# A change to a kernel

A Trainium2 kernel in raw Bass. Each change is traced through the code before it is run; then its result is given, and at the end why.

## The inputs

From the reference program:

~~~python
kernel_name = 'mk_flamingo_gated_d1_seqx_r4_4faa87'
~~~

The reference program's inputs, by name, type and shape:

~~~text
x: float32 [8, 512, 256]
ctx_1024: float32 [8, 512, 256]
g_xattn: float32 [1]
g_ffn: float32 [1]
L0_xattn_wq: float32 [256, 256]
L0_xattn_bq: float32 [256]
L0_xattn_wk: float32 [256, 256]
L0_xattn_bk: float32 [256]
L0_xattn_wv: float32 [256, 256]
L0_xattn_bv: float32 [256]
L0_xattn_wo: float32 [256, 256]
L0_xattn_bo: float32 [256]
L0_xattn_pos_bias: float32 [512, 512]
L0_xattn_gamma: float32 [256]
L0_xattn_beta: float32 [256]
L0_xattn_w1: float32 [256, 1024]
L0_xattn_b1: float32 [1024]
L0_xattn_w2: float32 [1024, 256]
L0_xattn_b2: float32 [256]
L0_ffn_W_r: float32 [256, 256]
L0_ffn_W_k: float32 [256, 256]
L0_ffn_W_v: float32 [256, 256]
L0_ffn_mu_r: float32 [256]
L0_ffn_mu_k: float32 [256]
~~~

## The kernel

This version passes the check below. Parts that the changes do not touch are left out, as marked.

~~~python
from contextlib import ExitStack
import concourse.bass as bass
from concourse import mybir
F32 = mybir.dt.float32
F32R = mybir.dt.float32r
ALU = mybir.AluOpType
ACT = mybir.ActivationFunctionType
AX_X = mybir.AxisListType.X
P = 128
BATCH = 8
T = 512
D = 256
H = 1024
BAND = 64
EPS = 1e-5
TT = T // P
DC = D // P
HC = H // P
NQ = HC // 2
PAIR = 1024
HD = 6
WIN = 2 * P
FAR = 64 + TT
# ... lines 24 to 29 stand in the diff
NVEC = C_GF + 1
def window(j):
    return min(max(j * P - BAND, 0), T - WIN)
def flamingo_gated_block(nc, A_x, A_ctx, A_vec, A_rows, A_far, A_pos, A_wk, A_wq, A_wv, A_wo,
                         A_w1, A_w2, A_fk, A_fr, A_fv, out):
    ctx = ExitStack()
    with ctx:
        def sb(name, cols, dt=F32):
# ... lines 38 to 40 left out
        ident = sb("ident", P)
        vec = sb("vec", NVEC)
        neg_bq = sb("neg_bq", DC)
        gates = sb("gates", 3)
        b1 = sb("b1", HC)
        neg_b1 = sb("neg_b1", HC)
        gamma_t = sb("gamma_t", D)
        beta_t = sb("beta_t", D)
        bo_rows = sb("bo_rows", D)
        gamma_rows = sb("gamma_rows", D)
        bias_rows = sb("bias_rows", D)
        bv_rows = sb("bv_rows", D)
        minus_half, minus_one, eps_col = sb("minus_half", TT), sb("minus_one", TT), sb("eps_col", TT)
        unit_cols = [PAIR] * (NU - 1) + [DC * D]
# ... lines 55 to 58 left out
        tile_rows = sb("tile_rows", TT * FAR, F32R)
        far_c = sb("far_c", T, F32R)
        c_col = sb("c_col", TT)
        sums_r = [sb(f"sums_r{part}", D, F32R) for part in range(2)]
# ... lines 63 to 65 left out
        emb = [sb(f"emb{p}", TT * D) for p in range(2)]
        norm = sb("norm", TT * D)
        emb_hi, emb_lo = sb("emb_hi", DC * T, F32R), sb("emb_lo", DC * T, F32R)
# ... lines 69 to 71 left out
        ek_hi, ek_lo = sb("ek_hi", TT * D, F32R), sb("ek_lo", TT * D, F32R)
        y_hi, y_lo = ek_hi, ek_lo
        ev_hi, ev_lo = sb("ev_hi", TT * D, F32R), sb("ev_lo", TT * D, F32R)
        sq_hi, sq_lo = ev_hi, ev_lo
        res = sb("res", TT * D)
        val = res
        a_rows = [sb(f"a_rows{p}", TT * D) for p in range(2)]
# ... lines 79 to 82 left out
        x_beta = sb("x_beta", TT * D)
        x1 = sb("x1", TT * D)
        xn_t = sb("xn_t", DC * (T + 1))
        x_in = sb("x_in", TT * D)
# ... lines 87 to 89 left out
        far_in = xr[:, 0:2 * TT * FAR]
        xr_hi, xr_lo = hid_hi[0], hid_lo[0]
        out_sb = sb("out_sb", TT * D)
        stage = [hid[0], hid[1], x1, out_sb]
        UNIT_STAGE = [0, 1, 0, 1, 2, 3, 2, 3]
        KINDS = ("head", "mid", "ff", "fin")
# ... lines 96 to 104 left out
        def bank(pair, b=0, n=512):
            o = pair * PAIR + 512 * b
            return ps[:, o:o + n]
# ... lines 108 to 111 left out
        vec_landed, rows_landed, far_landed = sem("vec_landed"), sem("rows_landed"), sem("far_landed")
        tile_rows_done, c_col_done, far_masked, far_turned = (sem("tile_rows_done"), sem("c_col_done"),
                                                              sem("far_masked"), sem("far_turned"))
# ... lines 115 to 121 left out
        w_lo_done = [sem(f"w_lo_done{u}") for u in range(NU)]
# ... lines 123 to 130 left out
        norm_done = {k: sem(f"norm_{k}_done") for k in ("head", "mid", "fin")}
        emb_bo_done, ff_sum_done = sem("emb_bo_done"), sem("ff_sum_done")
        a_scaled_done, a_rows_done = sem("a_scaled_done"), sem("a_rows_done")
        emb_done, emb_turned, emb_hi_done, emb_lo_done = (sem("emb_done"), sem("emb_turned"), sem("emb_hi_done"),
                                                          sem("emb_lo_done"))
        k_done, kmax_done, kbias_done = sem("k_done"), sem("kmax_done"), sem("kbias_done")
        ek_done, v_done, q_done, val_done, exp_q_done = (sem("ek_done"), sem("v_done"), sem("q_done"), sem("val_done"),
                                                         sem("exp_q_done"))
        ek_turned, ek_hi_done, ek_lo_done = sem("ek_turned"), sem("ek_hi_done"), sem("ek_lo_done")
        ev_done, ev_hi_done, ev_lo_done = sem("ev_done"), sem("ev_hi_done"), sem("ev_lo_done")
        den_done, num_done, den_read, recip_done = sem("den_done"), sem("num_done"), sem("den_read"), sem("recip_done")
# ... lines 142 to 146 left out
        beta_w1_done, b1_done = sem("beta_w1_done"), sem("b1_done")
# ... lines 148 to 168 left out
        def tile(ap, a, n=D):
            return ap[:, a * n:(a + 1) * n]
        def low(eng, dst, src, hi, ready, count, done):
            eng.wait_ge(ready, count)
            eng.tensor_tensor(dst, src, f32(hi), ALU.subtract).then_inc(done, 1)
# ... lines 174 to 177 left out
        def y_low(eng, n):
            low(eng, y_lo, y, y_hi, y_hi_done, n + 1, y_lo_done)
        def sq_low(eng, n):
            low(eng, sq_lo, xk, sq_hi, sq_hi_done, n + 1, sq_lo_done)
        def make_emb(eng, n, p):
            eng.wait_ge(ctx_landed, 16 * (n + 1))
            eng.wait_ge(norm_done["head"], TT * (n + 1))
            eng.tensor_tensor(emb[p], x_in, emb[p], ALU.add).then_inc(emb_done, 1)
# ... lines 186 to 212 left out
        HP = [0, 2, 0, 1]
# ... lines 214 to 216 left out
        W1_UNITS = (2, 3)
# ... lines 218 to 233 left out
        def _(sp):
            def batch_dma(sb_tile, dram, n):
                return sb_tile.rearrange("p (b a d) -> p b a d", b=1, a=TT), rows_of(dram, n)
            def load_x(n):
                after(sp, emb_done, n)
                sp.dma_start(*batch_dma(x_in, A_x, n)).then_inc(x_landed, 16)
# ... lines 240 to 252 left out
            sp.dma_start(vec, A_vec).then_inc(vec_landed, 16)
            load_x(1)
            load_ctx(1, 1)
            sp.dma_start(far_in, A_far).then_inc(far_landed, 16)
            for k, row in ((4, bv_rows), (2, bo_rows), (0, gamma_t), (0, gamma_rows), (1, beta_t), (3, bias_rows)):
                sp.dma_start(row, A_rows[:, k * D:(k + 1) * D]).then_inc(rows_landed, 16)
            for u in (2, 3):
                sp.wait_ge(w_lo_done[u - 2], 1)
# ... lines 261 to 266 left out
            for u in (6, 7):
                sp.wait_ge(w_lo_done[u - 2], 1)
# ... lines 269 to 286 left out
        def _(pool):
            def stats(kind, n):
# ... lines 289 to 292 left out
                pool.tensor_tensor(nm[kind], mvs[:, 0], minus_one, ALU.mult).then_inc(ve_done[kind], 1)
# ... lines 294 to 300 left out
                pool.tensor_tensor(nmr[kind], nm[kind], rs[kind], ALU.mult).then_inc(nmr_done[kind], 1)
            def with_row(dst, src, row, op, done):
                r = row.rearrange("p (o d) -> p o d", o=1).to_broadcast([P, TT, D])
# ... lines 304 to 307 left out
            def scale_a(n, p):
# ... lines 309 to 311 left out
                with_row(a_rows[p], norm, gamma_rows, ALU.mult, a_scaled_done)
# ... lines 313 to 315 left out
            def unit_low(u):
                pool.wait_ge(w_hi_done, u + 1)
                pool.tensor_tensor(w_lo[u], stage[UNIT_STAGE[u]], f32(w_hi[u]), ALU.subtract).then_inc(w_lo_done[u], 1)
            def emb_plus_bo(n, p):
                pool.wait_ge(emb_turned, n + 1)
                pool.wait_ge(rows_landed, 16 * 6)
                add_row(emb[p], bo_rows, emb_bo_done)
# ... lines 323 to 326 left out
            def ev_low(n):
                low(pool, ev_lo, val, ev_hi, ev_hi_done, n + 1, ev_lo_done)
            pool.memset(ident, 0.0).then_inc(ident_set, 1)
            pool.wait_ge(ident_set, 1)
            pool.affine_select(out=ident, in_=ident, compare_op=ALU.not_equal, fill=1.0, base=0,
# ... lines 332 to 336 left out
            stats("head", 0)
            for u in range(2):
                v = stage[2 + u].rearrange("p (a j) -> p a j", a=2)
                pool.wait_ge(pos_landed[u], 16)
                pool.affine_select(out=v, in_=v, compare_op=ALU.is_gt, fill=0.0, base=BAND + 2 * u * P,
                                   pattern=[[P, 2], [-1, T]], channel_multiplier=1).then_inc(pos_masked, 1)
                pool.wait_ge(pos_masked, 2 * u + 1)
# ... lines 344 to 360 stand in the diff
                ev_low(i)
                if has(a):
                    delta_of(pool, a)
                    xk_low(pool, a)
                    xr_low(pool, a)
                if has(d):
                    emb_plus_bo(d, 1 - p)
                y_low(pool, i)
                if has(e):
                    stats("head", e)
# ... lines 371 to 389 left out
            pool.tensor_tensor(xk, xk, xk, ALU.mult).then_inc(sq_done, 1)
            stats("fin", b)
        @block.vector
        def _(dve):
            def row_stats(kind, n, src, between=None):
# ... lines 395 to 397 left out
                if between is not None:
# ... lines 399 to 406 left out
            def head_stats(n):
                dve.wait_ge(x_landed, 16 * (n + 1))
                row_stats("head", n, x_in)
            def emb_low(n):
                dve.wait_ge(emb_hi_done, n + 1)
                dve.tensor_tensor(emb_lo, pair(0), f32(emb_hi), ALU.subtract).then_inc(emb_lo_done, 1)
            def key_max(n, src=1):
                dve.wait_ge(k_done, n + 1)
                after(dve, kbias_done, DC * n)
                dve.tensor_reduce(neg_kmax, pair(src).rearrange("p (c t) -> p c t", c=DC), AX_X, ALU.max, negate=True
                                  ).then_inc(kmax_done, 1)
                dve.wait_ge(kmax_done, n + 1)
                after(dve, ek_done, DC * n)
                for c in range(DC):
                    bk = vec[:, C_BK + c:C_BK + c + 1]
                    dve.tensor_scalar(kbias[:, c:c + 1], neg_kmax[:, c:c + 1], bk, bk, ALU.subtract, ALU.add
                                      ).then_inc(kbias_done, 1)
            def pos_max(u):
                dve.wait_ge(pos_masked, 2 * u + 2)
                dve.tensor_reduce(pos_nmax[:, 2 * u:2 * u + 2], stage[2 + u].rearrange("p (a j) -> p a j", a=2), AX_X,
                                  ALU.max, negate=True).then_inc(pos_max_done, 1)
            def keep_values(n, src=1):
                dve.wait_ge(v_done, n + 1)
                after(dve, scaled_done, TT * (n - 1))
                after(dve, norm_done["mid"], TT * n)
                if n == 0:
                    dve.wait_ge(rows_landed, 16 * 6)
                bv = bv_rows.rearrange("p (o d) -> p o d", o=1).to_broadcast([P, TT, D])
                dve.tensor_tensor(val.rearrange("p (a d) -> p a d", a=TT), pair(src).rearrange("p (a d) -> p a d", a=TT),
                                  bv, ALU.add).then_inc(val_done, 1)
            def sum_keys(n):
                after(dve, ek_rows_done, n)
                for c in range(DC):
                    dve.wait_ge(ek_done, DC * n + c + 1)
                    dve.tensor_reduce(tile(ek_sums, c, TT), tile(ek_t, c, T).rearrange("p (j t) -> p j t", j=TT), AX_X,
                                      ALU.add).then_inc(ek_summed, 1)
                dve.wait_ge(ek_summed, DC * (n + 1))
                after(dve, sums_done, 2 * n)
                dve.tensor_copy(ek_rows.rearrange("p (c k r) -> p c k r", c=DC, k=3)[:, :, :, 0:TT],
                                ek_sums.rearrange("p (c k j) -> p c k j", c=DC, k=1).to_broadcast([P, DC, 3, TT])
                                ).then_inc(ek_rows_done, 1)
# ... lines 448 to 450 left out
            def weigh_values(n):
                dve.wait_ge(val_done, n + 1)
                dve.tensor_tensor(val, pair(0), val, ALU.mult).then_inc(ev_done, 1)
            def unit_low(u):
                dve.wait_ge(w_hi_done, u + 1)
                n = unit_cols[u]
                raw, hi, lo = stage[UNIT_STAGE[u]][:, :n], f32(w_hi[u])[:, :n], w_lo[u][:, :n]
                if u in W1_UNITS:
                    k = u - W1_UNITS[0]
                    dve.scalar_tensor_tensor(out=lo, in0=raw, scalar=vec[:, C_GAMMA + k:C_GAMMA + k + 1], in1=hi,
                                             op0=ALU.mult, op1=ALU.subtract).then_inc(w_lo_done[u], 1)
                else:
                    dve.tensor_tensor(lo, raw, hi, ALU.subtract).then_inc(w_lo_done[u], 1)
            def sums_low(n, part):
                dve.wait_ge(sums_hi_done, 2 * n + part + 1)
                r = sums_r[part]
                dve.tensor_tensor(r[64:FAR], bank(2, part, D)[64:FAR], f32(r)[64:FAR], ALU.subtract).then_inc(sums_lo_done, 1)
            def recip(n, c):
                dve.wait_ge(den_done, DC * n + c + 1)
                dve.wait_ge(exp_q_done, DC * n + c + 1)
                if c == 0:
                    dve.wait_ge(ek_turned, n + 1)
                dve.scalar_tensor_tensor(out=tile(y, c, T), in0=tile(gate_q, c, T), scalar=1.0, in1=bank(1, c),
                                         op0=ALU.add, op1=ALU.mult).then_inc(den_read, 1)
                dve.wait_ge(den_read, DC * n + c + 1)
                dve.reciprocal(tile(y, c, T), tile(y, c, T)).then_inc(recip_done, 1)
            def make_y(n):
                for c in range(DC):
                    dve.wait_ge(num_done, DC * n + c + 1)
                    dve.wait_ge(recip_done, DC * n + c + 1)
                    dve.tensor_tensor(tile(y, c, T), bank(2, c), tile(y, c, T), ALU.mult).then_inc(y_done, 1)
            def scale_ff(n):
# ... lines 483 to 487 left out
                for a in range(TT):
                    dve.scalar_tensor_tensor(out=tile(x1_of(n), a), in0=tile(res, a), scalar=mv["ff"][:, 2 * a:2 * a + 1],
                                             in1=gamma_t, op0=ALU.subtract, op1=ALU.mult).then_inc(scaled_done, 1)
            def finish_x1(n):
                dve.wait_ge(rs_done["ff"], n + 1)
                dve.wait_ge(x_beta_done, n + 1)
                for a in range(TT):
                    dve.wait_ge(scaled_done, TT * n + a + 1)
                    dve.scalar_tensor_tensor(out=tile(x1_of(n), a), in0=tile(x1_of(n), a), scalar=rs["ff"][:, a:a + 1],
                                             in1=tile(x_beta, a), op0=ALU.mult, op1=ALU.add).then_inc(x1_done, 1)
# ... lines 498 to 510 left out
            def normalise_tiles(kind, src, tiles):
                dst = x_in if kind == "head" else norm
                for a in tiles:
                    dve.tensor_scalar(tile(dst, a), tile(src, a), rs[kind][:, a:a + 1], nmr[kind][:, a:a + 1],
                                      ALU.mult, ALU.add).then_inc(norm_done[kind], 1)
# ... lines 516 to 524 left out
            def mixed(n, dst, mu, done, chunks):
                for c in chunks:
                    dve.wait_ge(delta_done, DC * n + c + 1)
                    dve.scalar_tensor_tensor(out=tile(dst, c, T), in0=tile(delta_buf(n), c, T), scalar=vec[:, mu + c:mu + c + 1],
                                             in1=xn_t[:, c * (T + 1):c * (T + 1) + T], op0=ALU.mult, op1=ALU.add
# ... lines 530 to 534 left out
            def square(n):
                dve.wait_ge(relu_k_done, n + 1)
                dve.tensor_tensor(xk, xk, pair(key_pair(n)), ALU.mult).then_inc(sq_done, 1)
            def gate_ffn(n, parts=1, h=0):
# ... lines 539 to 542 left out
                dve.scalar_tensor_tensor(out=part(out_of(n)), in0=part(xr_of(n)), scalar=1.0, in1=part(pair(0)),
                                         op0=ALU.add, op1=ALU.mult).then_inc(gated_done, 1)
            def make_out(n, parts=1, h=0):
# ... lines 546 to 548 left out
                dve.scalar_tensor_tensor(out=part(out_of(n)), in0=part(out_of(n)), scalar=gates[:, 1:2],
                                         in1=part(x1_of(n)), op0=ALU.mult, op1=ALU.add).then_inc(out_done, 1)
            def attention_sum(n, p):
# ... lines 552 to 554 left out
                dve.wait_ge(ev_lo_done, n + 1)
# ... lines 556 to 558 left out
            def first_attention_sum():
                dve.wait_ge(emb_bo_done, 1)
                dve.wait_ge(ev_lo_done, 1)
                for h in range(2):
                    dve.wait_ge(*((wo_half_done, 1) if h == 0 else (wo_done, 1)))
                    dve.tensor_tensor(tile(res, h, 2 * D), bank(2, h), tile(emb[0], h, 2 * D), ALU.add
# ... lines 565 to 572 left out
            def a_low(n):
                dve.wait_ge(a_hi_done, DC * (n + 1))
                dve.tensor_tensor(a_lo, pair(2), f32(a_hi), ALU.subtract).then_inc(a_lo_done, 1)
            def make_b1():
                dve.wait_ge(beta_w1_done, 1)
                dve.tensor_tensor(b1, bank(3, 0, HC), vec[:, C_B1:C_B1 + HC], ALU.add).then_inc(b1_done, 1)
                dve.wait_ge(b1_done, 1)
                dve.tensor_scalar(neg_b1, b1, -1.0, None, ALU.mult).then_inc(neg_b1_done, 1)
            def hidden_low(n, q):
                j = NQ * n + q
                after(dve, w2_done, j - 1)
                for b in range(2):
                    m = 2 * q + b
                    dve.wait_ge(hid_shifted, 2 * j + b + 1)
                    dve.scalar_tensor_tensor(out=tile(hid_lo[q % 2], b, T), in0=bank(HP[q], b), scalar=neg_b1[:, m:m + 1],
                                             in1=tile(hid[q % 2], b, T), op0=ALU.max, op1=ALU.subtract
                                             ).then_inc(hid_lo_done, 1)
            dve.memset(ek_rows, 0.0).then_inc(const_set, 1)
            dve.memset(xn_t[:, 0:1], 0.0).then_inc(const_set, 1)
            dve.memset(xn_t[:, T + 1:T + 2], 0.0).then_inc(const_set, 1)
            head_stats(0)
            dve.wait_ge(nmr_done["head"], 1)
            normalise_tiles("head", x_in, range(TT - FIRST_DVE, TT))
            dve.wait_ge(ctx_landed, 16)
            dve.wait_ge(norm_done["head"], TT)
            for h in range(2):
                v = tile(emb[0], h, 2 * D)
# ... lines 600 to 611 stand in the diff
                dve.wait_ge(ew_hi_done, j // 2 * 2 + 2)
                dve.tensor_tensor(tile(ew_lo, j, WIN), ew_window(j), f32(tile(ew_hi, j, WIN)), ALU.subtract
                                  ).then_inc(ew_lo_done, 1)
            keys_low(0)
            dve.wait_ge(far_hi_done, 1)
            dve.tensor_tensor(far_c[32:64], bank(1, 1)[32:64], f32(far_c)[32:64], ALU.subtract).then_inc(far_lo_done, 1)
            keep_values(0, 3)
            sums_low(0, 0)
            weigh_values(0)
            recip(0, 0)
# ... lines 622 to 646 stand in the diff
            def step(i, p):
                a, b, d, e = i - 2, i - 1, i + 1, i + 2
                sums_low(i, 0)
                recip(i, 0)
                sums_low(i, 1)
                if has(a):
                    mix_k(a)
                if has(d):
                    emb_low(d)
# ... lines 656 to 661 left out
                if has(d):
                    key_max(d)
                if i == 1:
                    unit_low(6)
                    unit_low(7)
                if has(e):
                    head_stats(e)
                hidden_low(b, 2)
                if has(d):
                    sum_keys(d)
                attention_sum(i, p)
                hidden_low(b, 3)
# ... lines 674 to 679 left out
                ff_stats(b, lambda: a_low(i))
# ... lines 681 to 683 left out
                hidden_low(i, 0)
                hidden_low(i, 1)
                normalise_fin(b)
                if has(d):
                    keep_values(d)
# ... lines 689 to 692 left out
            hidden_low(b, 2)
# ... lines 694 to 696 left out
            hidden_low(b, 3)
# ... lines 698 to 720 left out
        def _(act):
            def normalise_tile(kind, src, a):
                act.activation(tile(x_in if kind == "head" else norm, a), tile(src, a), ACT.Identity, bias=nmr[kind][:, a:a + 1],
                               scale=rs[kind][:, a:a + 1]).then_inc(norm_done[kind], 1)
            def normalise(kind, n, src):
                if kind == "head":
                    after(act, emb_done, n)
                elif kind == "mid":
                    after(act, fin_turned, DC * (n - 1))
                else:
                    act.wait_ge(mid_turned, most(n + 2, BATCH))
                    act.wait_ge(a_scaled_done, most(n + 2, BATCH))
                act.wait_ge(nmr_done[kind], n + 1)
                for a in range(FIN_DVE if kind == "fin" else 0, TT - FIRST_DVE if kind == "mid" else TT):
                    normalise_tile(kind, src, a)
            def unit_high(u):
                act.wait_ge(unit_landed[u], unit_count(u))
                n = unit_cols[u]
                if u in W1_UNITS:
                    k = u - W1_UNITS[0]
                    act.activation(w_hi[u][:, :n], stage[UNIT_STAGE[u]][:, :n], ACT.Identity,
                                   scale=vec[:, C_GAMMA + k:C_GAMMA + k + 1]).then_inc(w_hi_done, 1)
                else:
                    act.activation(w_hi[u][:, :n], stage[UNIT_STAGE[u]][:, :n], ACT.Copy).then_inc(w_hi_done, 1)
            def emb_high(n):
                act.wait_ge(emb_turned, n + 1)
                act.activation(emb_hi, pair(0), ACT.Copy).then_inc(emb_hi_done, 1)
            def exp_keys(n, src=1):
                act.wait_ge(kbias_done, DC * (n + 1))
                after(act, y_lo_done, n)
                for c in range(DC):
                    act.activation(tile(ek_t, c, T), bank(src, c), ACT.Exp, bias=kbias[:, c:c + 1]).then_inc(ek_done, 1)
            def exp_q(n, src=1):
                act.wait_ge(q_done, n + 1)
                after(act, den_read, DC * n)
                for c in range(DC):
                    act.activation(tile(gate_q, c, T), bank(src, c), ACT.Exp, bias=neg_bq[:, c:c + 1], scale=-1.0
                                   ).then_inc(exp_q_done, 1)
# ... lines 759 to 762 left out
            def sums_high(n, part):
# ... lines 764 to 766 left out
                act.activation(sums_r[part][0:FAR], bank(2, part, D)[0:FAR], ACT.Copy).then_inc(sums_hi_done, 1)
            def ev_high(n):
                act.wait_ge(ev_done, n + 1)
                after(act, fv_done, n - 2)
                act.activation(ev_hi, val, ACT.Copy).then_inc(ev_hi_done, 1)
            def turned_copy(n):
                after(act, xr_done, DC * n)
                for c in range(DC):
                    o = c * (T + 1) + 1
                    act.wait_ge(fin_turned, DC * n + c + 1)
                    act.activation(xn_t[:, o:o + T], bank(2, c), ACT.Copy).then_inc(xn_t_done, 1)
# ... lines 778 to 788 left out
            def tanh_r(n):
                act.wait_ge(fr_done, n + 1)
                act.activation(xr_of(n), pair(2), ACT.Tanh, scale=0.5).then_inc(tanh_r_done, 1)
            def square_high(n):
                act.wait_ge(sq_done, n + 1)
                act.wait_ge(num_done, most(DC * (n + 3), DC * BATCH))
# ... lines 795 to 798 left out
            def a_high(n):
                after(act, w1_done, NQ * n)
                act.wait_ge(mid_turned, n + 1)
                for c in range(DC):
                    act.activation(tile(a_hi, c, T), bank(2, c), ACT.Copy).then_inc(a_hi_done, 1)
            def hidden_high(n, q):
# ... lines 805 to 809 left out
                for b in range(2):
                    m = 2 * q + b
                    act.activation(tile(hid_hi[q % 2], b, T), bank(HP[q], b), ACT.Relu,
                                   bias=b1[:, m:m + 1]).then_inc(hid_hi_done, 1)
                after(act, hid_lo_done, 2 * (j - 1))
                for b in range(2):
                    m = 2 * q + b
                    act.wait_ge(hid_hi_done, 2 * j + b + 1)
                    act.activation(tile(hid[q % 2], b, T), f32(tile(hid_hi[q % 2], b, T)), ACT.Identity,
                                   bias=neg_b1[:, m:m + 1]).then_inc(hid_shifted, 1)
            act.wait_ge(ident_set, 2)
            act.activation(c_col, ident[:, 0:TT], ACT.Tanh).then_inc(c_col_done, 1)
            act.wait_ge(x_landed, 16)
            for u in range(2):
                act.dma_start(stage[2 + u].rearrange("p (a j) -> p a j", a=2),
                              A_pos.rearrange("(a p) j -> p a j", p=P)[:, 2 * u:2 * u + 2]).then_inc(pos_landed[u], 16)
            load_unit(act, 1)
            act.wait_ge(nmr_done["head"], 1)
            for a in range(TT - FIRST_DVE):
                normalise_tile("head", x_in, a)
            unit_high(0)
            emb_high(0)
            act.wait_ge(vec_landed, 16)
            act.activation(neg_bq, vec[:, C_BQ:C_BQ + DC], ACT.Copy, scale=-1.0).then_inc(act_const, 1)
            act.activation(gates[:, 0:1], vec[:, C_GX:C_GX + 1], ACT.Tanh).then_inc(act_const, 1)
            act.activation(gates[:, 2:3], vec[:, C_GF:C_GF + 1], ACT.Tanh).then_inc(act_const, 1)
            for u in range(2):
                act.wait_ge(pos_max_done, u + 1)
                for a in range(2):
                    v = tile(stage[2 + u], a, T)
# ... lines 840 to 855 stand in the diff
            ek_high(0)
            act.wait_ge(far_turned, 1)
            act.activation(far_c[0:FAR], bank(1, 1)[0:FAR], ACT.Copy).then_inc(far_hi_done, 1)
            normalise("head", 1, x_in)
            sums_high(0, 0)
            act.activation(tile_rows, far_in[:, 0:TT * FAR], ACT.Copy).then_inc(tile_rows_done, 1)
            ev_high(0)
            act.wait_ge(v_done, 1)
            emb_high(1)
            act.activation(xk, pair(0), ACT.Copy).then_inc(emb_raw_done, 1)
            sums_high(0, 1)
            unit_high(2)
            unit_high(3)
            unit_high(4)
# ... lines 870 to 881 stand in the diff
            def step(i, p):
                a, b, d, e = i - 2, i - 1, i + 1, i + 2
                if has(d):
                    after(act, v_done, d)
                    emb_high(d)
                sums_high(i, 1)
                if i == 1:
# ... lines 889 to 898 left out
                if has(d):
                    exp_keys(d)
                hidden_high(b, 2)
                if has(e):
                    normalise("head", e, x_in)
                hidden_high(b, 3)
                normalise("mid", i, res)
                a_high(i)
                if has(d):
                    exp_q(d)
                hidden_high(i, 0)
                hidden_high(i, 1)
                normalise("fin", b, x1)
# ... lines 912 to 929 left out
            normalise("fin", b, x1_of(b))
# ... lines 931 to 937 left out
        def _(pe):
            def mm(o, s, m, start, stop):
                return pe.matmul(o, s, m, start=start, stop=stop, skip_group_check=True)
            def turn(dst, src, done, by_chunk=False):
                for c in range(DC):
                    for a in range(TT):
                        last = pe.transpose(bank(dst, c)[:, a * P:(a + 1) * P],
                                            src[:, D * a + c * P:D * a + (c + 1) * P], ident)
                    if by_chunk or c == DC - 1:
                        last.then_inc(done, 1)
            def turn_back(dst, src, done):
                for a in range(TT):
                    for c in range(DC):
                        last = pe.transpose(tile(pair(dst), a)[:, c * P:(c + 1) * P],
                                            src[:, T * c + a * P:T * c + (a + 1) * P], ident)
                last.then_inc(done, 1)
            def unit(u, k):
                return w_hi[u][:, 512 * k:512 * (k + 1)], w_lo[u][:, 512 * k:512 * (k + 1)]
            def channels_out(dst, w, act_hi, act_lo, lo_ready, lo_count, done, hi_ready=None, hi_count=0):
                hi, lo = w
# ... lines 958 to 965 left out
                for c in range(DC):
                    for k in range(DC):
                        last = mm(bank(dst, c), hi[:, D * k + c * P:D * k + (c + 1) * P], tile(act_lo, k, T),
                                  False, k == DC - 1)
                last.then_inc(done, 1)
            def rows_out(dst, w, act_hi, act_lo, lo_ready, lo_count, done, half_done=None, between=None):
                hi, lo = w
# ... lines 973 to 979 left out
                def low_part(tiles):
                    for a in tiles:
                        o = tile(pair(dst), a)
                        for k in range(DC):
                            s = act_lo[:, T * k + a * P:T * k + (a + 1) * P]
                            last = mm(o, s, tile(hi, k), False, a % 2 == 1 and k == DC - 1)
# ... lines 986 to 1000 left out
            def turn_emb(n, p):
                pe.wait_ge(emb_done, n + 1)
                after(pe, ev_done, n)
                turn(0, emb[p], emb_turned)
            def keys(n, dst=1):
                pe.wait_ge(emb_hi_done, n + 1)
                if dst == 1:
                    after(pe, den_read, DC * n)
                channels_out(dst, unit(0, 0), emb_hi, emb_lo, emb_lo_done, n + 1, k_done)
            def queries(n, dst=1, keys_in=1):
                if keys_in != 1:
                    pe.wait_ge(den_read, DC * n)
                elif dst == 1:
                    pe.wait_ge(ek_done, DC * (n + 1))
                    relus_read(NQ * (n - 1))
                channels_out(dst, unit(0, 1), emb_hi, emb_lo, emb_lo_done, n + 1, q_done)
            def values(n, dst=1):
                if dst == 1:
                    pe.wait_ge(exp_q_done, DC * (n + 1))
                rows_out(dst, unit(1, 0), emb_hi, emb_lo, emb_lo_done, n + 1, v_done)
            def turn_keys(n):
                pe.wait_ge(emb_lo_done, n + 1)
                relus_read(NQ * (n - 1) + 1)
                turn_back(0, ek_t, ek_turned)
            def near(dst, c, part, ew, first=False):
                for j in range(TT):
                    o = bank(dst, c)[:, window(j):window(j) + WIN]
                    for w in ew:
                        mm(o, part[:, D * j + c * P:D * j + (c + 1) * P], tile(w, j, WIN),
                           first and j == 0 and w is ew[0], False)
            def weigh(n, part, dst, hi, lo, lo_ready, done, between=None):
                near(dst, 0, hi, (ew_hi, ew_lo), True)
                if part == 0:
                    pe.wait_ge(lo_ready, n + 1)
                    near(dst, 0, lo, (ew_hi,))
                    after(pe, xn_t_done, DC * (n - 1))
                    relus_read(NQ * (n - 1) + 2)
                    pe.wait_ge(ek_rows_done, n + 1)
                    for c in range(DC):
                        last = pe.transpose(bank(2, 0)[0:FAR, c * P:(c + 1) * P], ek_rows[:, 96 * c:96 * c + FAR], ident)
                else:
                    o = bank(2, 1, D)[0:FAR]
                    for p in (hi, lo):
                        if p is lo:
                            pe.wait_ge(lo_ready, n + 1)
                        for j in range(TT):
                            last = mm(o, tile(tile_rows, j, FAR), tile(p, j), p is hi and j == 0, p is lo and j == TT - 1)
                last.then_inc(sums_done, 1)
                if part == 1:
                    near(dst, 0, lo, (ew_hi,))
                    if between is not None:
                        between()
                    pe.wait_ge(sums_lo_done, 2 * n + 2)
                near(dst, 1, hi, (ew_hi, ew_lo), True)
                near(dst, 1, lo, (ew_hi,))
                pe.wait_ge(sums_hi_done, 2 * n + part + 1)
                pe.wait_ge(sums_lo_done, 2 * n + part + 1)
                for c in range(DC):
                    mm(bank(dst, c), sums_r[part][0:FAR, c * P:(c + 1) * P], far_c[0:FAR], False, True).then_inc(done, 1)
            def weigh_first():
                pe.wait_ge(ew_lo_done, TT)
                pe.wait_ge(ek_rows_done, 1)
                for c in range(DC):
                    last = pe.transpose(bank(2, 0)[0:FAR, c * P:(c + 1) * P], ek_rows[:, 96 * c:96 * c + FAR], ident)
                last.then_inc(sums_done, 1)
                pe.wait_ge(ek_hi_done, 1)
                for c in range(DC):
                    near(1, c, ek_hi, (ew_hi, ew_lo), True)
                    pe.wait_ge(ek_lo_done, 1)
                    if c == 0:
                        pe.wait_ge(far_lo_done, 1)
# ... lines 1072 to 1085 stand in the diff
                        pe.wait_ge(a_hi_done, hi_count + k + 1)
                    for b in range(2):
                        m = 2 * q + b
                        for w in (w_hi, w_lo):
                            mm(bank(HP[q], b), w[2 + k][:, m * P:(m + 1) * P], tile(a_hi, k, T), k == 0 and w is w_hi, False)
                pe.wait_ge(a_lo_done, n + 1)
                for b in range(2):
                    m = 2 * q + b
                    for k in range(DC):
                        last = mm(bank(HP[q], b), w_hi[2 + k][:, m * P:(m + 1) * P], tile(a_lo, k, T), False, k == DC - 1)
                last.then_inc(w1_done, 1)
            def add_hidden(n, q):
                r = q % 2
                def add(part, act_part, a, last_part):
                    for b in range(2):
                        m = 2 * q + b
                        s = act_part[:, T * b + a * P:T * b + (a + 1) * P]
                        for w in part:
                            o = mm(tile(pair(3), a), s, tile(w[4 + m // 4], m % 4),
                                   q == 0 and a % 2 == 0 and b == 0 and part is hi_lo and w is w_hi,
# ... lines 1106 to 1114 left out
                for a in range(TT):
                    last = add(hi_only, hid_lo[r], a, True)
                    if q == NQ - 1 and a == TT // 2 - 1:
                        last.then_inc(ff_half_done, 1)
                last.then_inc(w2_done, 1)
# ... lines 1120 to 1123 left out
            def ffn_k(n):
                pe.wait_ge(emb_lo_done, most(n + 4, BATCH))
                channels_out(key_pair(n), unit(6, 0), xk_hi, xk_lo, xk_lo_done, n + 1, fk_done, xk_hi_done, DC * n)
            def ffn_r(n):
                pe.wait_ge(y_done, most(DC * (n + 3), DC * BATCH))
                pe.wait_ge(xn_t_done, DC * (n + 1))
                pe.wait_ge(xr_hi_done, n + 1)
                rows_out(2, unit(6, 1), xr_hi, xr_lo, xr_lo_done, n + 1, fr_done)
            def ffn_v(n, between=None):
                pe.wait_ge(sq_hi_done, n + 1)
                relus_read(most(NQ * (n + 1) + 3, NQ * BATCH))
# ... lines 1135 to 1140 stand in the diff
                    for a in range(2 * h, 2 * h + 2):
                        last = pe.transpose(bank(0, c)[:, a * P:(a + 1) * P],
                                            emb[0][:, D * a + c * P:D * a + (c + 1) * P], ident)
            last.then_inc(emb_turned, 1)
# ... lines 1145 to 1150 stand in the diff
                for a in range(TT):
                    lo, hi = max(a * P, w), min((a + 1) * P, w + WIN)
                    if lo < hi:
                        r = lo - a * P
                        src = stage[2 + a // 2][:, T * (a % 2) + j * P:T * (a % 2) + (j + 1) * P]
                        o = ew_window(j)[:, lo - w:hi - w]
                        if hi - lo == P:
                            last = pe.transpose(o, src, ident)
                        else:
# ... lines 1160 to 1198 stand in the diff
                a, b, d = i - 2, i - 1, i + 1
                pe.wait_ge(ek_hi_done, i + 1)
                pe.wait_ge(val_done, i + 1)
                weigh(i, 0, 1, ek_hi, ek_lo, ek_lo_done, den_done)
                if has(d):
                    turn_emb(d, 1 - p)
                pe.wait_ge(ev_hi_done, i + 1)
                pe.wait_ge(sums_lo_done, 2 * i + 1)
                weigh(i, 1, 2, ev_hi, ev_lo, ev_lo_done, num_done, lambda: add_hidden(b, 1))
                if has(a):
                    if a == 0:
                        for u in (6, 7):
                            pe.wait_ge(w_lo_done[u], 1)
                    ffn_k(a)
                if has(d):
                    keys(d)
# ... lines 1215 to 1217 left out
                pe.wait_ge(emb_lo_done, most(b + 3, BATCH))
# ... lines 1219 to 1222 left out
                rows_out(2, unit(1, 1), y_hi, y_lo, y_lo_done, i + 1, wo_done)
                pe.wait_ge(ek_done, most(DC * (b + 3), DC * BATCH))
                pe.wait_ge(den_read, most(DC * (b + 2), DC * BATCH))
# ... lines 1226 to 1232 left out
                if has(d):
                    queries(d)
# ... lines 1235 to 1239 left out
                if has(d):
                    values(d)
                    turn_keys(d)
# ... lines 1243 to 1250 left out
            pe.wait_ge(den_read, DC * BATCH)
# ... lines 1252 to 1265 left out
_SHAPE = (BATCH, T, D)
def kernel(x, ctx_1024, g_xattn, g_ffn, L0_xattn_wq, L0_xattn_bq, L0_xattn_wk, L0_xattn_bk, L0_xattn_wv, L0_xattn_bv,
# ... lines 1268 to 1274 left out
    vec = np.concatenate([columns(v) for v in (L0_xattn_bq, L0_xattn_bk, L0_xattn_gamma, L0_xattn_beta,
# ... lines 1276 to 1300 left out
~~~

## The check

Each version is built for the chip and then run in the instruction-level simulator with its race detector on. The run must end, and the outputs must be finite and agree with the reference within bounds. A version can fail by a data race, a semaphore race, a deadlock, NaN or inf, wrong values, a read of memory that it has not written, or a refusal by the build. The simulator fills memory that was never written with NaN and refuses most reads of bytes that still belong to an earlier tile.

## Change 1, to the kernel above

~~~diff
--- before.py
+++ after.py
@@ -24,6 +24,7 @@
 FIN_DVE = 3
 FIRST_DVE = 2
 NU = 8
+WARM = 24
 C_BQ, C_BK, C_GAMMA, C_BETA, C_MUR, C_MUK, C_B1 = range(0, 7 * DC, DC)
 C_GX = C_B1 + HC
 C_GF = C_GX + 1
@@ -344,17 +345,22 @@
                 pool.affine_select(out=v, in_=v, compare_op=ALU.is_gt, fill=0.0, base=BAND - 2 * u * P,
                                    pattern=[[-P, 2], [1, T]], channel_multiplier=-1).then_inc(pos_masked, 1)
             stats("head", 1)
+            pool.wait_ge(far_landed, 16)
+            pool.wait_ge(c_col_done, 2)
+            for a in range(TT):
+                v = tile(far_in, TT + a, FAR)
+                pool.tensor_scalar(v, v, c_col[:, a:a + 1], None, ALU.mult).then_inc(far_masked, 1)
             emb_plus_bo(0, 0)
             make_emb(pool, 1, 1)
             ev_low(0)
             low(pool, emb_lo, xk, emb_hi, emb_raw_done, 1, emb_lo_done)
             unit_low(4)
-            emb_plus_bo(1, 1)
-            unit_low(5)
             stats("mid", 0)
             scale_a(0, 0)
             stats("head", 2)
             make_emb(pool, 2, 0)
+            emb_plus_bo(1, 1)
+            unit_low(5)
             pool.wait_ge(dve_const, 4)
             def step(i, p):
                 a, b, d, e = i - 2, i - 1, i + 1, i + 2
@@ -600,12 +606,13 @@
                 dve.tensor_tensor(v, tile(x_in, h, 2 * D), v, ALU.add
                                   ).then_inc(*((emb_half_done, 1) if h == 0 else (emb_done, 1)))
             unit_low(0)
+            emb_low(0)
             pos_max(0)
-            emb_low(0)
+            dve.wait_ge(vec_landed, 16)
+            key_max(0)
             pos_max(1)
+            unit_low(1)
             head_stats(1)
-            key_max(0)
-            unit_low(1)
             dve.wait_ge(const_set, 3)
             sum_keys(0)
             for j in range(TT):
@@ -622,25 +629,25 @@
             sums_low(0, 1)
             recip(0, 1)
             make_y(0)
+            unit_low(2)
+            y_low(dve, 0)
             make_b1()
-            y_low(dve, 0)
-            unit_low(2)
+            unit_low(3)
             first_attention_sum()
             key_max(1)
             normalise_mid(0)
-            unit_low(3)
-            a_low(0)
-            head_stats(2)
-            sum_keys(1)
-            hidden_low(0, 0)
             dve.wait_ge(act_const, 3)
             dve.tensor_tensor(bias_rows, bias_rows, beta_t, ALU.add).then_inc(dve_const, 1)
             dve.tensor_scalar(gamma_t, gamma_t, gates[:, 0:1], None, ALU.mult).then_inc(dve_const, 1)
             dve.wait_ge(dve_const, 2)
             dve.tensor_scalar(beta_t, beta_t, gates[:, 0:1], None, ALU.mult).then_inc(dve_const, 1)
             dve.tensor_scalar(gates[:, 1:2], gates[:, 2:3], 0.5, None, ALU.mult).then_inc(dve_const, 1)
+            a_low(0)
+            head_stats(2)
+            sum_keys(1)
+            hidden_low(0, 0)
             hidden_low(0, 1)
-            keep_values(1)
+            keep_values(1, 3)
             keys_low(1)
             weigh_values(1)
             dve.wait_ge(dve_const, 4)
@@ -840,16 +847,11 @@
                     act.activation(v, v, ACT.Exp, bias=pos_nmax[:, 2 * u + a:2 * u + a + 1]).then_inc(pos_exp_done, 1)
                 if u == 0:
                     unit_high(1)
+                    exp_keys(0)
             act.wait_ge(c_col_done, 1)
             act.activation(c_col, pos_nmax, ACT.Exp).then_inc(c_col_done, 1)
-            exp_keys(0)
             act.wait_ge(act_const, 1)
             exp_q(0, 3)
-            act.wait_ge(far_landed, 16)
-            act.wait_ge(c_col_done, 2)
-            for a in range(TT):
-                v = tile(far_in, TT + a, FAR)
-                act.activation(v, v, ACT.Identity, scale=c_col[:, a:a + 1]).then_inc(far_masked, 1)
             for j in range(TT):
                 act.wait_ge(pos_turned, j // 2 + 1)
                 act.activation(tile(ew_hi, j, WIN), ew_window(j), ACT.Copy).then_inc(ew_hi_done, 1)
@@ -870,12 +872,12 @@
             unit_high(5)
             y_high(0)
             normalise("mid", 0, res)
+            exp_q(1, 0)
+            a_high(0)
             exp_keys(1)
-            a_high(0)
-            exp_q(1, 3)
-            normalise("head", 2, x_in)
             hidden_high(0, 0)
             hidden_high(0, 1)
+            normalise("head", 2, x_in)
             ek_high(1)
             sums_high(1, 0)
             ev_high(1)
@@ -1072,14 +1074,33 @@
                     near(1, c, ek_lo, (ew_hi,))
                     pe.wait_ge(sums_lo_done, 1)
                     mm(bank(1, c), sums_r[0][0:FAR, c * P:(c + 1) * P], far_c[0:FAR], False, True).then_inc(den_done, 1)
-            def fold_beta():
+            def fold_beta(m):
+                for k in range(DC):
+                    last = mm(bank(3, 0)[:, m:m + 1], stage[UNIT_STAGE[W1_UNITS[k]]][:, m * P:(m + 1) * P],
+                              vec[:, C_BETA + k:C_BETA + k + 1], m == 0 and k == 0, m == HC - 1 and k == DC - 1)
+                return last
+            def keys_and_beta():
+                hi, lo = unit(0, 0)
+                pe.wait_ge(emb_hi_done, 2)
+                pe.wait_ge(den_read, DC)
+                pe.wait_ge(val_done, 1)
                 for k in range(DC):
                     pe.wait_ge(unit_landed[W1_UNITS[k]], unit_count(W1_UNITS[k]))
-                for m in range(HC):
+                m = 0
+                for k in range(DC):
+                    for c in range(DC):
+                        for r in (hi, lo):
+                            mm(bank(1, c), r[:, D * k + c * P:D * k + (c + 1) * P], tile(emb_hi, k, T),
+                               k == 0 and r is hi, False)
+                            last = fold_beta(m)
+                            m += 1
+                last.then_inc(beta_w1_done, 1)
+                pe.wait_ge(emb_lo_done, 2)
+                for c in range(DC):
                     for k in range(DC):
-                        last = mm(bank(3, 0)[:, m:m + 1], stage[UNIT_STAGE[W1_UNITS[k]]][:, m * P:(m + 1) * P],
-                                  vec[:, C_BETA + k:C_BETA + k + 1], m == 0 and k == 0, m == HC - 1 and k == DC - 1)
-                last.then_inc(beta_w1_done, 1)
+                        last = mm(bank(1, c), hi[:, D * k + c * P:D * k + (c + 1) * P], tile(emb_lo, k, T),
+                                  False, k == DC - 1)
+                last.then_inc(k_done, 1)
             def hidden(n, q, hi_count=None):
                 for k in range(DC):
                     if hi_count is not None:
@@ -1135,6 +1156,8 @@
                 rows_out(0, unit(7, 0), sq_hi, sq_lo, sq_lo_done, n + 1, fv_done,
                          fv_half_done if n >= BATCH - 2 else None, between)
             pe.wait_ge(ident_set, 2)
+            for _ in range(WARM):
+                mm(bank(3, 1)[:, 0:P], ident, ident, True, True)
             for h in range(2):
                 pe.wait_ge(*((emb_half_done, 1) if h == 0 else (emb_done, 1)))
                 for c in range(DC):
@@ -1145,6 +1168,8 @@
             pe.wait_ge(w_lo_done[0], 1)
             keys(0)
             queries(0, 3)
+            pe.wait_ge(ek_done, DC)
+            turn_keys(0)
             pe.wait_ge(pos_exp_done, TT)
             for j in range(TT):
                 w = window(j)
@@ -1160,39 +1185,35 @@
                             last = mm(o, src, ident[:, r:r + hi - lo], True, True)
                 if j % 2 == 1:
                     last.then_inc(pos_turned, 1)
-            pe.wait_ge(ek_done, DC)
-            turn_keys(0)
+            pe.wait_ge(exp_q_done, DC)
+            pe.wait_ge(w_lo_done[1], 1)
+            values(0, 3)
             pe.wait_ge(far_masked, TT)
             for a in range(TT):
                 last = pe.transpose(bank(1, 1)[0:FAR, a * P:(a + 1) * P], tile(far_in, TT + a, FAR), ident)
             last.then_inc(far_turned, 1)
-            pe.wait_ge(exp_q_done, DC)
-            pe.wait_ge(w_lo_done[1], 1)
-            values(0, 3)
             weigh_first()
-            turn_emb(1, 1)
             pe.wait_ge(ev_hi_done, 1)
             pe.wait_ge(sums_lo_done, 1)
             pe.wait_ge(tile_rows_done, 1)
-            weigh(0, 1, 2, ev_hi, ev_lo, ev_lo_done, num_done)
-            pe.wait_ge(val_done, 1)
-            fold_beta()
+            weigh(0, 1, 2, ev_hi, ev_lo, ev_lo_done, num_done, lambda: turn_emb(1, 1))
+            keys_and_beta()
             pe.wait_ge(y_hi_done, 1)
             rows_out(2, unit(1, 1), y_hi, y_lo, y_lo_done, 1, wo_done, wo_half_done)
-            keys(1)
+            queries(1, 0)
             pe.wait_ge(b1_done, 1)
-            queries(1, 3)
+            values(1, 3)
             pe.wait_ge(norm_done["mid"], TT)
             turn(2, norm, mid_turned)
             for u in W1_UNITS:
                 pe.wait_ge(w_lo_done[u], 1)
-            pe.wait_ge(emb_lo_done, 2)
+            pe.wait_ge(exp_q_done, DC * 2)
             hidden(0, 0, 0)
             hidden(0, 1)
             pe.wait_ge(ek_done, DC * 2)
-            values(1)
             turn_keys(1)
             pe.wait_ge(w_lo_done[4], 1)
+            pe.wait_ge(val_done, 2)
             add_hidden(0, 0)
             pe.wait_ge(w_lo_done[5], 1)
             def step(i, p):
~~~

### Trace

1. The hunks in order.
 - `WARM = 24`.
 - Pool: masks `far_in` (moved from ACT), and puts `emb_plus_bo(1, 1)` and `unit_low(5)` after `make_emb(2, 0)`.
 - DVE, first part: `emb_low(0)` and `key_max(0)` come earlier, with a `vec_landed` wait.
 - DVE, second part: `unit_low(2)`, `y_low`, `make_b1`, `unit_low(3)` are reordered, the gate constants come earlier, and `keep_values(1, 3)` reads pair 3.
 - ACT: `exp_keys(0)` goes inside the pos loop, the far mask leaves, and `exp_q(1, 0)` comes first.
 - PE: interleaved `keys_and_beta`, warm matmuls into bank(3,1), `turn_keys(0)` earlier, `values(0, 3)` before the far transposes, `turn_emb(1, 1)` inside `weigh`, `queries(1, 0)`, `values(1, 3)`, and new waits `exp_q_done` 4 and `val_done` 2.

2. Warm matmuls: does anything read or share bank(3,1)? `ident_set` 2 is waited first, so `ident` is written. Each has start and stop true. Pair 3 is next written by `queries(0, 3)` on the same PE queue, and the Trainium skill's TensorE page says MATMULs complete in program order. Its start clears the bits. No engine reads pair 3 before `q_done`. Closed.

3. Far mask on Pool. `far_in` and `c_col` are SBUF and `[P,1]` is a legal scalar. Pool waits `far_landed` 16 and `c_col_done` 2 (ACT's Tanh, then Exp). ACT's removed `far_landed` wait also covered its read in `tile_rows`. ACT first waits `far_turned` 1, which follows PE's `far_masked` 4, which follows Pool's wait on the landed DMA. Pool's position after `stats("head", 1)` needs DVE's `head_stats(1)`, which needs `unit_low(1)` (ACT's `unit_high(1)`, inside u=0) and x_landed 32. None waits on far. Closed.

4. Startup cycle? DVE: `emb_low(0)`, `pos_max(0)`, `key_max(0)`, `pos_max(1)`. `key_max(0)` needs `k_done` 1. PE's `keys(0)` needs `emb_lo_done` 1 and `w_lo_done[0]`, both issued earlier on DVE. ACT at u=0: `pos_max_done` 1, two Exps, `unit_high(1)`, then `exp_keys(0)` on `kbias_done` 2. DVE's `pos_max(1)` needs only Pool's masks. ACT u=1 then proceeds. PE waits `ek_done` 2, then `pos_exp_done` 4. No cycle.

5. `turn_keys(0)` before the pos transposes writes pair 0. Its earlier readers are `emb_high(0)` and `emb_low(0)`, and `emb_lo_done` 1 is waited. Could `ew_window` be pair 0? Its definition is left out. In the passing code pos transposes were followed by `turn_keys(0)` with no wait on `ew_lo_done`, while pair 1 held unread keys and pair 3 queries. That leaves pair 2, so the swap does not collide.

6. `values(0, 3)` waits `exp_q_done` 2 before overwriting the queries. The far transposes go into bank(1,1) after `ek_done` 2, and ACT's `exp_keys` follows `key_max` through `kbias_done`; both readers are finished.

7. `turn_emb(1, 1)` in `weigh(0, 1, 2, ...)`. ACT's `emb_high(1)` precedes `sums_high(0, 1)`, so `emb_turned` 2 must come before PE's wait `sums_lo_done` 2. In `weigh`, `between()` stands just before `pe.wait_ge(sums_lo_done, 2 * n + 2)`. The earlier `ev_lo_done` 1 comes from Pool's `ev_low(0)`, ahead of the `emb_raw_done` wait. `turn_emb` waits `ev_done` 1, so `weigh_values` has read pair 0; `ek_hi_done` and `ek_lo_done` were waited in `weigh_first`. Ordered.

8. `keys_and_beta`. m runs 0..7: DC*DC*2 = 8 = HC, every column covered. The fold's start is only at m=0, k=0, so bits of bank(3,0) clear once. Column m's k=0 overwrites and k=1 adds. Its start cannot clear the keys' groups: those are in banks (1,0) and (1,1), with start at k=0, hi. `den_read` 2 frees pair 1 and `val_done` 1 frees pair 3. Low parts wait `emb_lo_done` 2. `unit_landed` of units 2 and 3 depends on `w_lo_done[0]` and `[1]`, already issued. `hid[0]` and `hid[1]` as stages are overwritten only by `hidden_high`, which comes after later PE work. The W1 units get their values.

9. `queries(1, 0)` takes neither branch, so has no own wait on pair 0. Readers: `emb_high(1)` and the `xk` copy. PE has waited `emb_hi_done` 2 and `emb_lo_done` 2; the latter follows Pool's `emb_raw_done` 1, raised by the copy. Both readers are done. `hidden(0, 0)` overwrites pair 0 after `exp_q_done` 4, so ACT's `exp_q(1, 0)` has finished.

10. `values(1, 3)` follows `b1_done` 1 (bank(3,0) read) and `val_done` 1 (bank(3,1) read). `add_hidden(0, 0)` into pair 3 waits `val_done` 2, from `keep_values(1, 3)`. DVE reaches that after `hidden_low(0, 1)`, which needs `hid_shifted` 4 from ACT, and ACT needs only PE's `hidden(0, 1)`, issued before that wait. `hidden_low` waits on `w2_done` j-1, at most 0 here. No loop. `values` no longer delays `hidden`.

11. ACT's new order: `exp_q(1, 0)` needs `q_done` 2; `a_high(0)` needs `mid_turned`, behind PE's `values(1, 3)` and `b1_done`. DVE reaches `make_b1` after `y_low`, which needs ACT's `y_high(0)`, earlier on ACT. `exp_keys(1)` needs `key_max(1)`, before `normalise_mid(0)` on DVE, and `y_lo_done` 1. `sum_keys(1)` waits `ek_done` 4 after `a_low(0)`; ACT issues it after `a_high(0)`. Satisfied.

12. DVE constants earlier: `gamma_t` and `beta_t` landed, since `keep_values(0, 3)` waited rows 96; `act_const` 3 is early. `scale_ff` runs later. The chain through `dve_const` 2 is unchanged.

13. Does `unit_low(5)` behind `make_emb(2, 0)` lock SP? SP waits `w_lo_done[5]` before loading unit 7. Pool now needs x(2) and ctx(2) first. If SP issued those loads after that wait, this would be a cycle. The six lines between the units 2,3 wait and the units 6,7 wait are left out; they have room for units 4,5 and both loads. Printed lines do not show a cycle. The rest: `make_emb(2, 0)` needs ACT's `normalise("head", 2)`, now after `hidden_high(0, 1)`, which needs PE before its `w_lo_done[5]` wait. `emb_plus_bo(1, 1)` needs `emb_turned` 2 only, and comes before the step.

14. Weighing: every moved PSUM write has a covering wait. The riskiest new access is `queries(1, 0)` over pair 0, closed by `pe.wait_ge(emb_lo_done, 2)` in `keys_and_beta`. The unseen SP order is the remaining deadlock risk. The forecast is a pass.

Verdict before the run: it passes the check (chance of passing: 82 in 100).

### Result

The version passed the check. It also gave the right result on a Trainium2 chip.

## Why change 1 passed

A near version failed with a data race:

~~~text
RaceCondition: Single-core race (core 0)
READ(vec) without proper synchronization with prior op WRITE(vec) that updates vec_landed to 16, but this READ only waited on vec_landed >= 0. The prior op is SDMA packets on HWDGE queue of SP (qSPDynamicHW) engines 0,1,2,3,4,5,6,7,8,9,10,11,12,13,14,15 (#4 on engine 0).
Prior Instruction I-56 :  SP DMACopy out=[dt.float32@vec_set:[[22, 128], [1, 22]]] in=[dt.float32@in_vec_set:[[22, 128], [1, 22]]] queue=qSPDynamicHW mode=Copy oob_is_err=True cce_op=AluOpType.bypass single_packet=False ant_dge_precooked=True  update:S[vec_landed]+=16
[cut]
~~~

From that version to this one:

~~~diff
--- before.py
+++ after.py
@@ -609,4 +609,5 @@
             emb_low(0)
             pos_max(0)
+            dve.wait_ge(vec_landed, 16)
             key_max(0)
             pos_max(1)
~~~

The place that could most easily have broken is `key_max(0)` on DVE. It reads `vec[:, C_BK + c:C_BK + c + 1]` as the pointer scalar of its `tensor_scalar`, and `vec` is filled by the DMA `sp.dma_start(vec, A_vec).then_inc(vec_landed, 16)`. The change moves `key_max(0)` ahead of `pos_max(1)` and `head_stats(1)`.

What keeps it right is the new line `dve.wait_ge(vec_landed, 16)` directly in front. It also covers later DVE reads of `vec`, such as `unit_low(2)`.

The near version lacks exactly that line, and its message reports a READ of `vec` that "only waited on vec_landed >= 0" against the SP DMA. The message as cut does not name the reader; `key_max(0)` is the likely one, as the first printed DVE read of `vec` after the missing wait.

Before the change, `pos_max(1)` and `head_stats(1)` stood ahead of `key_max(0)`. A likely protection there is indirect: `head_stats(1)` waits `x_landed` 32, and SP issues `load_x(1)` right after the `vec` DMA on the same queue. The Trainium skill's page "DMA: Bandwidth & Descriptors" says that a DMA's semaphore increment lands only after every earlier write from that SDMA engine, so that wait also covers `vec` if both DMAs use the same 16 engines.

The deciding rule, from the code and the message: an engine reading the destination of a DMA on SP's HWDGE queue needs a wait ahead of the read that covers that DMA's completion, here its full count of 16.

The trace in hindsight. No step decided it: step 1 listed "with a `vec_landed` wait", and step 4 examined `key_max(0)` only for cycles, so the read of `vec` was never tested. Step 14 named `queries(1, 0)` as the riskiest access; its closing line does hold.

Step 3 holds: on DVE `head_stats(1)` now follows `unit_low(1)`, and the waits it names are as printed.

Step 10 is false in its last sentence, that `values` "no longer delays `hidden`": before the change `values(1)` came after `hidden(0, 1)` on PE, and now `values(1, 3)` comes ahead of `hidden(0, 0)`. Step 13 is false in one word: `emb_plus_bo(1, 1)` does not need `emb_turned` 2 only, since it also waits `rows_landed` 96, which `emb_plus_bo(0, 0)` has already passed.

Step 5 inferred pair 2 for `ew_window`, whose definition is left out, and step 13 rested on left-out SP lines; the pass settles both doubts for the simulator, and the chip run gave the right result.

To carry over. When a change moves an instruction earlier on its queue, list every operand it reads, pointer scalars included, and find for each DMA-filled one the wait that covers its completion and still comes first.
